# A change to a kernel

A Trainium2 kernel in raw Bass. Each change is traced through the code before it is run; then its result is given, and at the end why.

## The inputs

From the reference program:

~~~python
kernel_name = 'mk_conv_seq_d1_conv_nchw192_8aa788'
_drawn_inputs = setup_inputs
def setup_inputs(seed: int = 0):
    np.random.seed(seed)
    _w = jnp.asarray
    def _rec_inputs():
        import jax
        import jax.numpy as jnp
        _gk = jax.random.key(seed)
        x = -0.0001538 + 1 * jax.random.normal(jax.random.fold_in(_gk, 1), (8, 192, 64, 64), jnp.float32)
        return x
    x = _rec_inputs()
    def _L0_conv_setup():
        import jax, jax.numpy as jnp
        import numpy as np
        LATENT = 96
        RDK = LATENT ** 0.5
        key = jax.random.key(seed)
        k1, k2, k3, k4, k5 = jax.random.split(key, 5)
        B, C, H, W = (8, 192, 64, 64)
        x = jax.random.normal(k1, (B, C, H, W), dtype=jnp.float32)
        Wt = jax.random.normal(k2, (3 * LATENT, C), dtype=jnp.float32) * 0.05
        bt = jax.random.normal(k3, (3 * LATENT,), dtype=jnp.float32) * 0.05
        Wd = jax.random.normal(k4, (C, LATENT), dtype=jnp.float32) * 0.05
        bd = jax.random.normal(k5, (C,), dtype=jnp.float32) * 0.05
        return {'x': x, 'Wt': Wt, 'bt': bt, 'Wd': Wd, 'bd': bd}
    _L0_conv_all = _L0_conv_setup()
    _L0_conv_in = {k: v for k, v in _L0_conv_all.items() if k in ('Wt', 'bt', 'Wd', 'bd', )}
    del _L0_conv_all
    return {
        "x": x,
        "L0_conv_Wt": _L0_conv_in["Wt"],
        "L0_conv_bt": _L0_conv_in["bt"],
        "L0_conv_Wd": _L0_conv_in["Wd"],
        "L0_conv_bd": _L0_conv_in["bd"],
    }
def setup_inputs(seed=0):
    import zlib
    import numpy as np
    out = dict(_drawn_inputs(seed))
    spreads = {}
    factors = {'L0_conv_Wt': 4.226}
    for name, (base, spread) in spreads.items():
        noise = np.random.default_rng([zlib.crc32(name.encode()), seed]).standard_normal(out[name].shape)
        drawn = base * np.exp(spread * noise) if base else spread * noise
        out[name] = jnp.asarray(drawn.astype(out[name].dtype))
    for name, factor in factors.items():
        out[name] = (out[name] * factor).astype(out[name].dtype)
    return out
~~~

## The kernel

This version passes the check below.

~~~python
from contextlib import ExitStack
import concourse.bass as bass
from concourse import mybir
F32 = mybir.dt.float32
F32R = mybir.dt.float32r
ALU = mybir.AluOpType
ACT = mybir.ActivationFunctionType
AX = mybir.AxisListType
def attention_conv_kernel(nc, x, wt, wd, out):
    B, C, N = x.shape
    L = wd.shape[0] - 1
    HALVES = 2
    CH = C // HALVES
    P = 128
    CHUNK = 512
    CHUNKS = N // CHUNK
    QT = N // P
    KT = CHUNK // P
    QB = N // CHUNK
    MAXES = KT * QB
    VG = 4
    MADE = 2 * QB + QT // VG
    SCALE = float(L) ** -0.5
    RING = 4
    SBANKS = 3
    ONES = 4
    LAG = 2
    xh = x.rearrange("b (h c) n -> b c h n", h=HALVES)
    oh = out.rearrange("b (h c) n -> b c h n", h=HALVES)
    ctx = ExitStack()
    with ctx:
        def sb(name, shape, dt=F32):
            return ctx.enter_context(nc.sbuf_tensor(name, shape, dt))
        def bank(name):
            return ctx.enter_context(nc.psum_tensor(name, [P, CHUNK], F32))
        def sem(name):
            return ctx.enter_context(nc.semaphore(name))
        wt_sb = sb("wt_sb", [CH + 1, HALVES, 3 * L])
        wd_sb = sb("wd_sb", [L + 1, C])
        x_sb = sb("x_sb", [CH + 1, HALVES, N])
        q_hi = sb("q_hi", [L + 1, N], F32R)
        q_lo = sb("q_lo", [L, N], F32R)
        k_hi = sb("k_hi", [L + 1, N], F32R)
        k_lo = sb("k_lo", [L, N], F32R)
        v_hi = sb("v_hi", [P, QT, L + 2], F32R)
        v_lo = sb("v_lo", [P, QT, L + 2], F32R)
        k_max = sb("k_max", [L, KT, P], F32R)
        part_max = sb("part_max", [P, KT, QB])
        neg_max = sb("neg_max", [P, KT], F32R)
        p_hi = sb("p_hi", [P, RING, CHUNK], F32R)
        p_lo = sb("p_lo", [P, RING, CHUNK], F32R)
        acc_sb = sb("acc_sb", [L + 1, CHUNK])
        sums = sb("sums", [P, KT])
        inverse = sb("inverse", [P, KT])
        inverse_row = sb("inverse_row", [1, CHUNK])
        inverse_all = sb("inverse_all", [P, CHUNK])
        attended = sb("attended", [L + 1, CHUNK])
        x_res = sb("x_res", [CH, HALVES, CHUNK])
        y_sb = sb("y_sb", [CH, HALVES, CHUNK])
        s_bank = [bank(f"s_bank{i}") for i in range(SBANKS)]
        m_bank = [bank(f"m_bank{i}") for i in range(2)]
        y_bank = [bank(f"y_bank{i}") for i in range(HALVES)]
        acc_bank = bank("acc_bank")
        weights_in = sem("weights_in")
        ones_set = sem("ones_set")
        x_in = [sem(f"x_in{i}") for i in range(QB)]
        made = sem("made")
        hi_done = sem("hi_done")
        lo_done = sem("lo_done")
        k_copied = sem("k_copied")
        max_made = sem("max_made")
        max_taken = sem("max_taken")
        neg_max_done = sem("neg_max_done")
        max_row_in = sem("max_row_in")
        s_made = sem("s_made")
        p_hi_done = sem("p_hi_done")
        p_done = sem("p_done")
        p_lo_done = sem("p_lo_done")
        pv_done = sem("pv_done")
        acc_out = sem("acc_out")
        sums_in = sem("sums_in")
        inverse_done = sem("inverse_done")
        inverse_row_in = sem("inverse_row_in")
        inverse_spread = sem("inverse_spread")
        attended_done = sem("attended_done")
        y_made = sem("y_made")
        x_res_in = sem("x_res_in")
        y_done = sem("y_done")
        y_out = sem("y_out")
        def last_of(n):
            return n * 27 // MAXES
        KINDS = [("k", 0)] + [("q", i) for i in range(QB)] + [("k", i) for i in range(1, QB)] \
            + [("v", g) for g in range(QT // VG)]
        READY = 1 + QB
        AFTER = [[] for _ in KINDS]
        for n in range(MAXES):
            AFTER[READY + n * (MADE - READY) // MAXES].append(n)
        block = ctx.enter_context(nc.Block())
        @block.sync
        def _(sp):
            sp.dma_start(wt_sb[:, :, :], wt).then_inc(weights_in, 16)
            sp.dma_start(wd_sb[:, :], wd).then_inc(weights_in, 16)
            def load_x(b):
                for i in range(QB):
                    s = slice(i * CHUNK, (i + 1) * CHUNK)
                    sp.dma_start(x_sb[0:CH, :, s], xh[b, :, :, s]).then_inc(x_in[i], 16)
            def move_max_row(c, j):
                sp.wait_ge(neg_max_done, c + 1)
                row = k_hi[L:L + 1, bass.ds(j * CHUNK, CHUNK)].rearrange("o (p t) -> o p t", t=KT)
                sp.dma_start(row.bitcast(F32), neg_max[:, :].bitcast(F32)).then_inc(max_row_in, 16)
            def finish(c, b, j):
                sp.wait_ge(y_done, HALVES * c)
                sp.dma_start(x_res[:, :, :], xh[b, :, :, bass.ds(j * CHUNK, CHUNK)]).then_inc(x_res_in, 16)
                sp.wait_ge(acc_out, c + 1)
                sp.dma_start(sums[:, :], acc_sb[0:1, :].rearrange("o (p t) -> o p t", t=KT)).then_inc(sums_in, 16)
                sp.wait_ge(inverse_done, c + 1)
                sp.dma_start(inverse_row[0:1, :].rearrange("o (p t) -> o p t", t=KT), inverse[:, :])\
                    .then_inc(inverse_row_in, 16)
                sp.wait_ge(inverse_row_in, 16 * (c + 1))
                sp.wait_ge(attended_done, c)
                sp.dma_start(inverse_all[:, :], inverse_row[0:1, None, :].to_broadcast([1, P, CHUNK]))\
                    .then_inc(inverse_spread, 16)
            def store(c, b, j):
                sp.wait_ge(y_done, HALVES * (c + 1))
                sp.dma_start(oh[b, :, :, bass.ds(j * CHUNK, CHUNK)], y_sb[:, :, :]).then_inc(y_out, 16)
            def image(b, last=False):
                c = b * CHUNKS
                move_max_row(c, 0)
                if not last:
                    sp.wait_ge(made, MADE * (b + 1))
                    load_x(b + 1)
                move_max_row(c + 1, 1)
                with sp.Fori(1, CHUNKS - 1) as j:
                    finish(c + j - 1, b, j - 1)
                    move_max_row(c + j + 1, j + 1)
                    store(c + j - 1, b, j - 1)
                for j in (CHUNKS - 2, CHUNKS - 1):
                    finish(c + j, b, j)
                    store(c + j, b, j)
            load_x(0)
            with sp.Fori(0, B - 1) as b:
                image(b)
            image(B - 1, last=True)
            sp.wait_ge(y_out, 16 * B * CHUNKS)
        @block.gpsimd
        def _(pool):
            nc.gpsimd.memset(v_hi[:, :, 0:1].bitcast(F32), 1.0).then_inc(ones_set, 1)
            nc.gpsimd.memset(v_lo[:, :, 0:1].bitcast(F32), 0.0).then_inc(ones_set, 1)
            def finish(c):
                pool.wait_ge(inverse_spread, 16 * (c + 1))
                pool.wait_ge(y_made, HALVES * c)
                nc.gpsimd.tensor_tensor(attended[:, :], acc_sb[:, :], inverse_all[0:L + 1, :], ALU.mult)\
                    .then_inc(attended_done, 1)
            with pool.Fori(0, B * CHUNKS) as c:
                finish(c)
        @block.tensor
        def _(pe):
            def max_products(c, ns):
                for n in ns:
                    if n == 0:
                        pe.wait_ge(k_copied, c + 1)
                    if n >= 2:
                        pe.wait_ge(max_taken, MAXES * c + n - 1)
                    kt, qb = n // QB, n % QB
                    nc.tensor.matmul(m_bank[n % 2][:, :], k_max[:, kt, :], q_hi[0:L, qb * CHUNK:(qb + 1) * CHUNK],
                                     start=True, stop=True).then_inc(max_made, 1)
            def make(b):
                for u, (kind, i) in enumerate(KINDS):
                    if u >= SBANKS:
                        pe.wait_ge(lo_done, MADE * b + u - SBANKS + 1)
                    dst = s_bank[u % SBANKS]
                    blocks = [i]
                    if kind != "v" and (kind == "q" or i == 0):
                        pe.wait_ge(x_in[i], 16 * (b + 1))
                    if kind == "v":
                        for t in range(VG):
                            q = (i * VG + t) * P
                            for h in range(HALVES):
                                last = nc.tensor.matmul(dst[:, t * L:(t + 1) * L], x_sb[0:CH + h, h, q:q + P],
                                                        wt_sb[0:CH + h, h, L:2 * L], start=(h == 0), stop=(h == 1))
                    else:
                        o = 0 if kind == "q" else 2 * L
                        for h in range(HALVES):
                            last = nc.tensor.matmul(dst[0:L, :], wt_sb[0:CH + h, h, o:o + L],
                                                    x_sb[0:CH + h, h, i * CHUNK:(i + 1) * CHUNK],
                                                    start=(h == 0), stop=(h == 1))
                    last.then_inc(made, 1)
                    if u == READY:
                        pe.wait_ge(hi_done, MADE * b + READY)
                    max_products(b * CHUNKS, AFTER[u])
            def add_pv(c, t):
                pe.wait_ge(p_lo_done, QT * c + t + 1)
                for i, (v, p) in enumerate(((v_hi, p_hi), (v_lo, p_hi), (v_hi, p_lo))):
                    last = nc.tensor.matmul(acc_bank[0:L + 1, :], v[:, t, 0:L + 1], p[:, t % RING, :],
                                            start=(t == 0 and i == 0), stop=(t == QT - 1 and i == 2))
                last.then_inc(pv_done, 1)
            def project(c):
                pe.wait_ge(attended_done, c + 1)
                pe.wait_ge(y_done, HALVES * c)
                for h in range(HALVES):
                    nc.tensor.matmul(y_bank[h][0:CH, :], wd_sb[:, h * CH:(h + 1) * CH], attended[:, :],
                                     start=True, stop=True).then_inc(y_made, 1)
            def chunk(c, j, first=False, last=False):
                pe.wait_ge(max_row_in, 16 * (c + 1))
                k = bass.ds(j * CHUNK, CHUNK)
                n = 0
                for t in range(QT):
                    q = slice(t * P, (t + 1) * P)
                    dst = s_bank[t % SBANKS][:, :]
                    nc.tensor.matmul(dst, q_hi[:, q], k_hi[:, k], start=True, stop=False)
                    nc.tensor.matmul(dst, q_hi[0:L, q], k_lo[:, k], start=False, stop=False)
                    nc.tensor.matmul(dst, q_lo[:, q], k_hi[0:L, k], start=False, stop=True).then_inc(s_made, 1)
                    if not last:
                        m = n
                        while n < MAXES and last_of(n) == t:
                            n += 1
                        max_products(c + 1, range(m, n))
                    if t == QT - 1 and not first:
                        project(c - 1)
                    if t >= LAG:
                        if t == LAG and not first:
                            pe.wait_ge(acc_out, c)
                        add_pv(c, t - LAG)
                for t in range(QT - LAG, QT):
                    add_pv(c, t)
            pe.wait_ge(weights_in, 32)
            pe.wait_ge(ones_set, ONES)
            with pe.Fori(0, B) as b:
                c = b * CHUNKS
                make(b)
                pe.wait_ge(lo_done, MADE * (b + 1))
                chunk(c, 0, first=True)
                with pe.Fori(1, CHUNKS - 1) as j:
                    chunk(c + j, j)
                chunk(c + CHUNKS - 1, CHUNKS - 1, last=True)
                project(c + CHUNKS - 1)
        @block.scalar
        def _(act):
            def copy_k(c, j):
                act.wait_ge(max_made, MAXES * c)
                src = k_hi[0:L, bass.ds(j * CHUNK, CHUNK)].rearrange("l (p t) -> l t p", t=KT)
                nc.scalar.activation(k_max[:, :, :], src, ACT.Copy).then_inc(k_copied, 1)
            def make_hi(b):
                for u, (kind, i) in enumerate(KINDS):
                    act.wait_ge(made, MADE * b + u + 1)
                    src = s_bank[u % SBANKS]
                    if kind == "v":
                        nc.scalar.activation(v_hi[:, i * VG:(i + 1) * VG, 1:L + 1],
                                             src[:, 0:VG * L].rearrange("p (t l) -> p t l", t=VG), ACT.Copy)\
                            .then_inc(hi_done, 1)
                    else:
                        dst = q_hi if kind == "q" else k_hi
                        nc.scalar.activation(dst[0:L, i * CHUNK:(i + 1) * CHUNK], src[0:L, :], ACT.Copy)\
                            .then_inc(hi_done, 1)
                    if u == 0:
                        act.wait_ge(hi_done, MADE * b + 1)
                        copy_k(b * CHUNKS, 0)
            def chunk(c, first=False):
                for t in range(QT):
                    s = s_bank[t % SBANKS][:, :]
                    act.wait_ge(s_made, QT * c + t + 1)
                    if t >= RING or not first:
                        act.wait_ge(pv_done, QT * c + t - RING + 1)
                    nc.scalar.activation(p_hi[:, t % RING, :], s, ACT.Exp, scale=SCALE).then_inc(p_hi_done, 1)
                    nc.scalar.activation(s, s, ACT.Exp, scale=SCALE).then_inc(p_done, 1)
                act.wait_ge(pv_done, QT * (c + 1))
                act.wait_ge(attended_done, c)
                nc.scalar.activation(acc_sb[:, :], acc_bank[0:L + 1, :], ACT.Copy).then_inc(acc_out, 1)
            with act.Fori(0, B) as b:
                c = b * CHUNKS
                make_hi(b)
                act.wait_ge(hi_done, MADE * (b + 1))
                copy_k(c + 1, 1)
                chunk(c, first=True)
                with act.Fori(1, CHUNKS - 1) as j:
                    copy_k(c + j + 1, j + 1)
                    chunk(c + j)
                chunk(c + CHUNKS - 1)
        @block.vector
        def _(dve):
            def take_max(c, n):
                dve.wait_ge(max_made, MAXES * c + n + 1)
                kt, qb = n // QB, n % QB
                nc.vector.tensor_reduce(part_max[:, kt, qb:qb + 1], m_bank[n % 2][:, :], axis=AX.X, op=ALU.max)\
                    .then_inc(max_taken, 1)
                if n == MAXES - 1:
                    dve.wait_ge(max_taken, MAXES * (c + 1))
                    dve.wait_ge(max_row_in, 16 * c)
                    nc.vector.tensor_reduce(neg_max[:, :], part_max[:, :, :], axis=AX.X, op=ALU.max, negate=True)\
                        .then_inc(neg_max_done, 1)
            def make_lo(b):
                for u, (kind, i) in enumerate(KINDS):
                    dve.wait_ge(hi_done, MADE * b + u + 1)
                    src = s_bank[u % SBANKS]
                    if kind == "v":
                        at = (slice(None), slice(i * VG, (i + 1) * VG), slice(1, L + 1))
                        nc.vector.tensor_tensor(v_lo[at], src[:, 0:VG * L].rearrange("p (t l) -> p t l", t=VG),
                                                v_hi[at], ALU.subtract).then_inc(lo_done, 1)
                    else:
                        hi, lo = (q_hi, q_lo) if kind == "q" else (k_hi, k_lo)
                        at = (slice(0, L), slice(i * CHUNK, (i + 1) * CHUNK))
                        nc.vector.tensor_tensor(lo[at], src[0:L, :], hi[at], ALU.subtract).then_inc(lo_done, 1)
                    for n in AFTER[u]:
                        take_max(b * CHUNKS, n)
            def invert(c):
                dve.wait_ge(sums_in, 16 * (c + 1))
                nc.vector.reciprocal(inverse[:, :], sums[:, :]).then_inc(inverse_done, 1)
            def add_x(c):
                dve.wait_ge(x_res_in, 16 * (c + 1))
                dve.wait_ge(y_out, 16 * c)
                for h in range(HALVES):
                    dve.wait_ge(y_made, HALVES * c + h + 1)
                    nc.vector.tensor_tensor(y_sb[:, h, :], y_bank[h][0:CH, :], x_res[:, h, :], ALU.add)\
                        .then_inc(y_done, 1)
            def chunk(c, first=False, last=False):
                n = 0
                for t in range(QT):
                    if not last:
                        while n < MAXES and last_of(n) == t:
                            take_max(c + 1, n)
                            n += 1
                    dve.wait_ge(p_done, QT * c + t + 1)
                    nc.vector.tensor_tensor(p_lo[:, t % RING, :], s_bank[t % SBANKS][:, :], p_hi[:, t % RING, :],
                                            ALU.subtract).then_inc(p_lo_done, 1)
                    if t == 8 and not first:
                        invert(c - 1)
                if not first:
                    add_x(c - 1)
            nc.vector.memset(x_sb[CH:CH + 1, :, :], 1.0).then_inc(ones_set, 1)
            nc.vector.memset(q_hi[L:L + 1, :].bitcast(F32), 1.0).then_inc(ones_set, 1)
            with dve.Fori(0, B) as b:
                c = b * CHUNKS
                make_lo(b)
                chunk(c, first=True)
                with dve.Fori(1, CHUNKS - 1) as j:
                    chunk(c + j)
                chunk(c + CHUNKS - 1, last=True)
                invert(c + CHUNKS - 1)
                add_x(c + CHUNKS - 1)
def kernel(x, L0_conv_Wt, L0_conv_bt, L0_conv_Wd, L0_conv_bd):
    import numpy as np
    import concourse.bacc as bacc
    from concourse.bass_utils import run_bass_kernel_spmd
    x = np.asarray(x)
    w, bt, wd, bd = (np.asarray(a) for a in (L0_conv_Wt, L0_conv_bt, L0_conv_Wd, L0_conv_bd))
    B, C, H, W = x.shape
    CH = C // 2
    halves = np.ascontiguousarray(w.T).reshape(2, CH, w.shape[0]).transpose(1, 0, 2)
    last = np.stack([np.zeros_like(bt), bt])[None]
    arrays = {
        "x_dram": np.ascontiguousarray(x.reshape(B, C, H * W)),
        "wt_dram": np.ascontiguousarray(np.concatenate([halves, last])),
        "wd_dram": np.ascontiguousarray(np.concatenate([bd[None], wd.T])),
    }
    nc = bacc.Bacc("TRN2", target_bir_lowering=False, num_devices=1)
    args = [nc.dram_tensor(n, a.shape, mybir.dt.from_np(a.dtype), kind="ExternalInput").ap() for n, a in arrays.items()]
    out = nc.dram_tensor("out_dram", arrays["x_dram"].shape, mybir.dt.from_np(x.dtype), kind="ExternalOutput").ap()
    attention_conv_kernel(nc, *args, out)
    r = run_bass_kernel_spmd(nc, [arrays], core_ids=[0])
    return r.results[0]["out_dram"].reshape(B, C, H, W)
~~~

## The check

Each version is built for the chip and then run in the instruction-level simulator with its race detector on. The run must end, and the outputs must be finite and agree with the reference within bounds. A version can fail by a data race, a semaphore race, a deadlock, NaN or inf, wrong values, a read of memory that it has not written, or a refusal by the build. The simulator fills memory that was never written with NaN and refuses most reads of bytes that still belong to an earlier tile.

## Change 1, to the kernel above

~~~diff
--- before.py
+++ after.py
@@ -6,12 +6,14 @@
 ALU = mybir.AluOpType
 ACT = mybir.ActivationFunctionType
 AX = mybir.AxisListType
-def attention_conv_kernel(nc, x, wt, wd, out):
+def attention_conv_kernel(nc, x, wt, bt, wd, out):
     B, C, N = x.shape
     L = wd.shape[0] - 1
+    W3 = 3 * L
+    P = 128
+    R = C - P
     HALVES = 2
     CH = C // HALVES
-    P = 128
     CHUNK = 512
     CHUNKS = N // CHUNK
     QT = N // P
@@ -22,11 +24,22 @@
     MADE = 2 * QB + QT // VG
     SCALE = float(L) ** -0.5
     RING = 4
-    SBANKS = 3
-    ONES = 4
     LAG = 2
-    xh = x.rearrange("b (h c) n -> b c h n", h=HALVES)
-    oh = out.rearrange("b (h c) n -> b c h n", h=HALVES)
+    STAGES = 2
+    INVERT_SLOT = 6
+    SPLIT_SLOT = [4, 26]
+    PROJECT_SLOT = [16, 19]
+    def max_slot(n):
+        return 1 + n * 26 // MAXES
+    MAX_IN_SLOT = [[n for n in range(MAXES) if max_slot(n) == t] for t in range(QT)]
+    KINDS = [("k", 0)] + [("q", i) for i in range(QB)] + [("k", i) for i in range(1, QB)] \
+        + [("v", g) for g in range(QT // VG)]
+    READY = 1 + QB
+    AFTER = [[] for _ in KINDS]
+    for n in range(MAXES):
+        AFTER[READY + 1 + n * (MADE - READY - 4) // MAXES].append(n)
+    y_view = out.rearrange("b (h c) n -> b c h n", h=HALVES)
+    x_view = x.rearrange("b (h c) n -> b c h n", h=HALVES)
     ctx = ExitStack()
     with ctx:
         def sb(name, shape, dt=F32):
@@ -35,9 +48,16 @@
             return ctx.enter_context(nc.psum_tensor(name, [P, CHUNK], F32))
         def sem(name):
             return ctx.enter_context(nc.semaphore(name))
-        wt_sb = sb("wt_sb", [CH + 1, HALVES, 3 * L])
-        wd_sb = sb("wd_sb", [L + 1, C])
-        x_sb = sb("x_sb", [CH + 1, HALVES, N])
+        x_stage = sb("x_stage", [P, STAGES, 2, CHUNK])
+        x_hi = sb("x_hi", [P, 2, N], F32R)
+        x_lo = sb("x_lo", [P, 2, N], F32R)
+        wa_hi = sb("wa_hi", [P, W3], F32R)
+        wa_lo = sb("wa_lo", [P, W3], F32R)
+        wb_mix = sb("wb_mix", [P, W3], F32R)
+        wb_bias = sb("wb_bias", [R + 2, W3], F32R)
+        bias_lo = sb("bias_lo", [R + 2, W3], F32R)
+        wd_hi = sb("wd_hi", [L + 1, C], F32R)
+        wd_lo = sb("wd_lo", [L + 1, C], F32R)
         q_hi = sb("q_hi", [L + 1, N], F32R)
         q_lo = sb("q_lo", [L, N], F32R)
         k_hi = sb("k_hi", [L + 1, N], F32R)
@@ -54,16 +74,27 @@
         inverse = sb("inverse", [P, KT])
         inverse_row = sb("inverse_row", [1, CHUNK])
         inverse_all = sb("inverse_all", [P, CHUNK])
-        attended = sb("attended", [L + 1, CHUNK])
+        att = sb("att", [L + 1, CHUNK])
+        att_hi = sb("att_hi", [L + 1, CHUNK], F32R)
+        att_lo = sb("att_lo", [L + 1, CHUNK], F32R)
         x_res = sb("x_res", [CH, HALVES, CHUNK])
         y_sb = sb("y_sb", [CH, HALVES, CHUNK])
-        s_bank = [bank(f"s_bank{i}") for i in range(SBANKS)]
+        wa_in = x_stage[:, 0, 0, 0:W3]
+        wb_in = x_stage[:, 0, 1, 0:W3]
+        bias_in = x_stage[R:R + 2, 1, 0, 0:W3]
+        wd_in = x_stage[0:L + 1, 1, 1, 0:C]
+        s_bank = [bank(f"s_bank{i}") for i in range(RING)]
         m_bank = [bank(f"m_bank{i}") for i in range(2)]
-        y_bank = [bank(f"y_bank{i}") for i in range(HALVES)]
+        y_bank = bank("y_bank")
         acc_bank = bank("acc_bank")
         weights_in = sem("weights_in")
+        w_hi_done = sem("w_hi_done")
+        w_lo_done = sem("w_lo_done")
+        bias_moved = sem("bias_moved")
         ones_set = sem("ones_set")
-        x_in = [sem(f"x_in{i}") for i in range(QB)]
+        x_in = [sem(f"x_in{i}") for i in range(STAGES)]
+        x_hi_done = sem("x_hi_done")
+        x_lo_done = sem("x_lo_done")
         made = sem("made")
         hi_done = sem("hi_done")
         lo_done = sem("lo_done")
@@ -82,77 +113,119 @@
         inverse_done = sem("inverse_done")
         inverse_row_in = sem("inverse_row_in")
         inverse_spread = sem("inverse_spread")
-        attended_done = sem("attended_done")
+        att_done = sem("att_done")
         y_made = sem("y_made")
         x_res_in = sem("x_res_in")
         y_done = sem("y_done")
         y_out = sem("y_out")
-        def last_of(n):
-            return n * 27 // MAXES
-        KINDS = [("k", 0)] + [("q", i) for i in range(QB)] + [("k", i) for i in range(1, QB)] \
-            + [("v", g) for g in range(QT // VG)]
-        READY = 1 + QB
-        AFTER = [[] for _ in KINDS]
-        for n in range(MAXES):
-            AFTER[READY + n * (MADE - READY) // MAXES].append(n)
+        def cols(j):
+            return bass.ds(j * CHUNK, CHUNK)
+        def x_blocks(c):
+            return QB + c
+        def stage0_loads(blocks):
+            return blocks - QB + QB // STAGES
+        def walk(eng, make, chunk):
+            make(0)
+            chunk(0, 0, 0, first=True)
+            with eng.Fori(0, B - 1) as b:
+                c = b * CHUNKS
+                with eng.Fori(1, CHUNKS - 1) as j:
+                    chunk(c + j, b, j)
+                chunk(c + CHUNKS - 1, b, CHUNKS - 1, last=True)
+                make(b + 1)
+                chunk(c + CHUNKS, b + 1, 0, first=True)
+            c = (B - 1) * CHUNKS
+            with eng.Fori(1, CHUNKS - 1) as j:
+                chunk(c + j, B - 1, j, final=True)
+            chunk(c + CHUNKS - 1, B - 1, CHUNKS - 1, last=True, final=True)
         block = ctx.enter_context(nc.Block())
         @block.sync
         def _(sp):
-            sp.dma_start(wt_sb[:, :, :], wt).then_inc(weights_in, 16)
-            sp.dma_start(wd_sb[:, :], wd).then_inc(weights_in, 16)
-            def load_x(b):
-                for i in range(QB):
-                    s = slice(i * CHUNK, (i + 1) * CHUNK)
-                    sp.dma_start(x_sb[0:CH, :, s], xh[b, :, :, s]).then_inc(x_in[i], 16)
-            def move_max_row(c, j):
+            def load_x(stage, b, j):
+                for dst, c0, c1, part in ((slice(0, R), P, C, 1), (slice(R, P), P, C, 1), (slice(0, P), 0, P, 0)):
+                    sp.dma_start(x_stage[dst, stage, part, :], x[b, c0:c1, cols(j)]).then_inc(x_in[stage], 16)
+            def y_stored(c):
+                sp.wait_ge(y_out, 16 * (c + 1))
+            def move_max_row(c, j, stored=None):
                 sp.wait_ge(neg_max_done, c + 1)
-                row = k_hi[L:L + 1, bass.ds(j * CHUNK, CHUNK)].rearrange("o (p t) -> o p t", t=KT)
+                if stored is not None:
+                    y_stored(stored)
+                row = k_hi[L:L + 1, cols(j)].rearrange("o (p t) -> o p t", t=KT)
                 sp.dma_start(row.bitcast(F32), neg_max[:, :].bitcast(F32)).then_inc(max_row_in, 16)
             def finish(c, b, j):
-                sp.wait_ge(y_done, HALVES * c)
-                sp.dma_start(x_res[:, :, :], xh[b, :, :, bass.ds(j * CHUNK, CHUNK)]).then_inc(x_res_in, 16)
+                sp.dma_start(x_res[:, :, :], x_view[b, :, :, cols(j)]).then_inc(x_res_in, 16)
                 sp.wait_ge(acc_out, c + 1)
                 sp.dma_start(sums[:, :], acc_sb[0:1, :].rearrange("o (p t) -> o p t", t=KT)).then_inc(sums_in, 16)
                 sp.wait_ge(inverse_done, c + 1)
                 sp.dma_start(inverse_row[0:1, :].rearrange("o (p t) -> o p t", t=KT), inverse[:, :])\
                     .then_inc(inverse_row_in, 16)
                 sp.wait_ge(inverse_row_in, 16 * (c + 1))
-                sp.wait_ge(attended_done, c)
                 sp.dma_start(inverse_all[:, :], inverse_row[0:1, None, :].to_broadcast([1, P, CHUNK]))\
                     .then_inc(inverse_spread, 16)
-            def store(c, b, j):
                 sp.wait_ge(y_done, HALVES * (c + 1))
-                sp.dma_start(oh[b, :, :, bass.ds(j * CHUNK, CHUNK)], y_sb[:, :, :]).then_inc(y_out, 16)
-            def image(b, last=False):
-                c = b * CHUNKS
-                move_max_row(c, 0)
-                if not last:
-                    sp.wait_ge(made, MADE * (b + 1))
-                    load_x(b + 1)
-                move_max_row(c + 1, 1)
-                with sp.Fori(1, CHUNKS - 1) as j:
-                    finish(c + j - 1, b, j - 1)
-                    move_max_row(c + j + 1, j + 1)
-                    store(c + j - 1, b, j - 1)
-                for j in (CHUNKS - 2, CHUNKS - 1):
-                    finish(c + j, b, j)
-                    store(c + j, b, j)
-            load_x(0)
-            with sp.Fori(0, B - 1) as b:
-                image(b)
-            image(B - 1, last=True)
-            sp.wait_ge(y_out, 16 * B * CHUNKS)
+                sp.dma_start(y_view[b, :, :, cols(j)], y_sb[:, :, :]).then_inc(y_out, 16)
+            def make(b):
+                if isinstance(b, int):
+                    for j in range(STAGES, QB):
+                        sp.wait_ge(x_lo_done, 2 * (j - STAGES + 1))
+                        load_x(j % STAGES, 0, j)
+                move_max_row(b * CHUNKS, 0)
+            def chunk(c, b, j, first=False, last=False, final=False):
+                if not first and not final:
+                    sp.wait_ge(x_lo_done, 2 * (x_blocks(c) - 1))
+                    load_x(0, b + 1, j)
+                if first:
+                    if not isinstance(c, int):
+                        finish(c - 1, b - 1, CHUNKS - 1)
+                else:
+                    finish(c - 1, b, j - 1)
+                if last and not final:
+                    sp.wait_ge(x_lo_done, 2 * x_blocks(c))
+                    y_stored(c - 1)
+                    load_x(0, b + 1, 0)
+                elif last:
+                    y_stored(c - 1)
+                else:
+                    move_max_row(c + 1, j + 1, None if isinstance(c, int) and c == 0 else c - 1)
+            for src, dst in ((wt[0:P, :], wa_in), (wt[P:C, :], wb_in[0:R, :]), (wt[P:C, :], wb_in[R:P, :]),
+                             (bt.to_broadcast([2, W3]), bias_in), (wd, wd_in)):
+                sp.dma_start(dst, src).then_inc(weights_in, 16)
+            sp.wait_ge(w_lo_done, 4)
+            for j in range(STAGES):
+                load_x(j, 0, j)
+            sp.dma_start(wb_bias[R + 1:R + 2, :].bitcast(F32), bias_lo[R:R + 1, :].bitcast(F32)).then_inc(bias_moved, 16)
+            walk(sp, make, chunk)
+            finish(B * CHUNKS - 1, B - 1, CHUNKS - 1)
         @block.gpsimd
         def _(pool):
+            def split_x(blocks, j, part, rows, stage=0):
+                pool.wait_ge(x_hi_done, blocks)
+                nc.gpsimd.tensor_tensor(x_lo[0:rows, part, cols(j)], x_stage[0:rows, stage, part, :],
+                                        x_hi[0:rows, part, cols(j)], ALU.subtract).then_inc(x_lo_done, 1)
+            def finish(c):
+                pool.wait_ge(inverse_spread, 16 * (c + 1))
+                for dst in (att, att_hi):
+                    nc.gpsimd.tensor_tensor(dst[:, :], acc_sb[:, :], inverse_all[0:L + 1, :], ALU.mult)\
+                        .then_inc(att_done, 1)
+                pool.wait_ge(att_done, 3 * c + 2)
+                nc.gpsimd.tensor_tensor(att_lo[:, :], att[:, :], att_hi[:, :], ALU.subtract).then_inc(att_done, 1)
+            def make(b):
+                if isinstance(b, int):
+                    for j in range(QB):
+                        split_x(j + 1, j, 1, R, stage=j % STAGES)
+            def chunk(c, b, j, first=False, last=False, final=False):
+                if not first and not final:
+                    split_x(x_blocks(c), j, 0, P)
+                    split_x(x_blocks(c), j, 1, R)
+                if not isinstance(c, int) or c > 0:
+                    finish(c - 1)
+                if last and not final:
+                    split_x(x_blocks(c) + 1, 0, 0, P)
+                    split_x(x_blocks(c) + 1, 0, 1, R)
             nc.gpsimd.memset(v_hi[:, :, 0:1].bitcast(F32), 1.0).then_inc(ones_set, 1)
             nc.gpsimd.memset(v_lo[:, :, 0:1].bitcast(F32), 0.0).then_inc(ones_set, 1)
-            def finish(c):
-                pool.wait_ge(inverse_spread, 16 * (c + 1))
-                pool.wait_ge(y_made, HALVES * c)
-                nc.gpsimd.tensor_tensor(attended[:, :], acc_sb[:, :], inverse_all[0:L + 1, :], ALU.mult)\
-                    .then_inc(attended_done, 1)
-            with pool.Fori(0, B * CHUNKS) as c:
-                finish(c)
+            walk(pool, make, chunk)
+            finish(B * CHUNKS - 1)
         @block.tensor
         def _(pe):
             def max_products(c, ns):
@@ -166,84 +239,102 @@
                                      start=True, stop=True).then_inc(max_made, 1)
             def make(b):
                 for u, (kind, i) in enumerate(KINDS):
-                    if u >= SBANKS:
-                        pe.wait_ge(lo_done, MADE * b + u - SBANKS + 1)
-                    dst = s_bank[u % SBANKS]
-                    blocks = [i]
-                    if kind != "v" and (kind == "q" or i == 0):
-                        pe.wait_ge(x_in[i], 16 * (b + 1))
+                    if u >= RING:
+                        pe.wait_ge(lo_done, MADE * b + u - RING + 1)
+                    dst = s_bank[u % RING]
+                    if isinstance(b, int) and (kind == "q" or u == 0):
+                        pe.wait_ge(x_hi_done, i + 1)
+                        pe.wait_ge(x_lo_done, 2 * (i + 1))
+                    elif u == 0:
+                        pe.wait_ge(x_hi_done, QB * (b + 1))
+                        pe.wait_ge(x_lo_done, 2 * QB * (b + 1))
                     if kind == "v":
                         for t in range(VG):
-                            q = (i * VG + t) * P
-                            for h in range(HALVES):
-                                last = nc.tensor.matmul(dst[:, t * L:(t + 1) * L], x_sb[0:CH + h, h, q:q + P],
-                                                        wt_sb[0:CH + h, h, L:2 * L], start=(h == 0), stop=(h == 1))
+                            q = slice((i * VG + t) * P, (i * VG + t + 1) * P)
+                            s = slice(L, 2 * L)
+                            o = dst[:, t * L:(t + 1) * L]
+                            nc.tensor.matmul(o, x_hi[:, 0, q], wa_hi[:, s], start=True, stop=False)
+                            nc.tensor.matmul(o, x_hi[:, 0, q], wa_lo[:, s], start=False, stop=False)
+                            nc.tensor.matmul(o, x_lo[:, 0, q], wa_hi[:, s], start=False, stop=False)
+                            nc.tensor.matmul(o, x_hi[:, 1, q], wb_mix[:, s], start=False, stop=False)
+                            last = nc.tensor.matmul(o, x_lo[0:R + 2, 1, q], wb_bias[:, s], start=False, stop=True)
                     else:
-                        o = 0 if kind == "q" else 2 * L
-                        for h in range(HALVES):
-                            last = nc.tensor.matmul(dst[0:L, :], wt_sb[0:CH + h, h, o:o + L],
-                                                    x_sb[0:CH + h, h, i * CHUNK:(i + 1) * CHUNK],
-                                                    start=(h == 0), stop=(h == 1))
+                        s = slice(0, L) if kind == "q" else slice(2 * L, 3 * L)
+                        m = slice(i * CHUNK, (i + 1) * CHUNK)
+                        o = dst[0:L, :]
+                        nc.tensor.matmul(o, wa_hi[:, s], x_hi[:, 0, m], start=True, stop=False)
+                        nc.tensor.matmul(o, wa_lo[:, s], x_hi[:, 0, m], start=False, stop=False)
+                        nc.tensor.matmul(o, wa_hi[:, s], x_lo[:, 0, m], start=False, stop=False)
+                        nc.tensor.matmul(o, wb_mix[:, s], x_hi[:, 1, m], start=False, stop=False)
+                        last = nc.tensor.matmul(o, wb_bias[:, s], x_lo[0:R + 2, 1, m], start=False, stop=True)
                     last.then_inc(made, 1)
                     if u == READY:
                         pe.wait_ge(hi_done, MADE * b + READY)
                     max_products(b * CHUNKS, AFTER[u])
+                pe.wait_ge(lo_done, MADE * (b + 1))
             def add_pv(c, t):
                 pe.wait_ge(p_lo_done, QT * c + t + 1)
                 for i, (v, p) in enumerate(((v_hi, p_hi), (v_lo, p_hi), (v_hi, p_lo))):
                     last = nc.tensor.matmul(acc_bank[0:L + 1, :], v[:, t, 0:L + 1], p[:, t % RING, :],
                                             start=(t == 0 and i == 0), stop=(t == QT - 1 and i == 2))
                 last.then_inc(pv_done, 1)
-            def project(c):
-                pe.wait_ge(attended_done, c + 1)
-                pe.wait_ge(y_done, HALVES * c)
-                for h in range(HALVES):
-                    nc.tensor.matmul(y_bank[h][0:CH, :], wd_sb[:, h * CH:(h + 1) * CH], attended[:, :],
-                                     start=True, stop=True).then_inc(y_made, 1)
-            def chunk(c, j, first=False, last=False):
+            def project(c, h):
+                if h == 0:
+                    pe.wait_ge(att_done, 3 * (c + 1))
+                else:
+                    pe.wait_ge(y_done, HALVES * c + h)
+                s = slice(h * CH, (h + 1) * CH)
+                nc.tensor.matmul(y_bank[0:CH, :], wd_hi[:, s], att_hi[:, :], start=True, stop=False)
+                nc.tensor.matmul(y_bank[0:CH, :], wd_lo[:, s], att_hi[:, :], start=False, stop=False)
+                nc.tensor.matmul(y_bank[0:CH, :], wd_hi[:, s], att_lo[:, :], start=False, stop=True)\
+                    .then_inc(y_made, 1)
+            def chunk(c, b, j, first=False, last=False, final=False):
+                start = isinstance(c, int) and c == 0
                 pe.wait_ge(max_row_in, 16 * (c + 1))
-                k = bass.ds(j * CHUNK, CHUNK)
-                n = 0
                 for t in range(QT):
                     q = slice(t * P, (t + 1) * P)
-                    dst = s_bank[t % SBANKS][:, :]
-                    nc.tensor.matmul(dst, q_hi[:, q], k_hi[:, k], start=True, stop=False)
-                    nc.tensor.matmul(dst, q_hi[0:L, q], k_lo[:, k], start=False, stop=False)
-                    nc.tensor.matmul(dst, q_lo[:, q], k_hi[0:L, k], start=False, stop=True).then_inc(s_made, 1)
+                    dst = s_bank[t % RING][:, :]
+                    nc.tensor.matmul(dst, q_hi[:, q], k_hi[:, cols(j)], start=True, stop=False)
+                    nc.tensor.matmul(dst, q_hi[0:L, q], k_lo[:, cols(j)], start=False, stop=False)
+                    nc.tensor.matmul(dst, q_lo[:, q], k_hi[0:L, cols(j)], start=False, stop=True).then_inc(s_made, 1)
                     if not last:
-                        m = n
-                        while n < MAXES and last_of(n) == t:
-                            n += 1
-                        max_products(c + 1, range(m, n))
-                    if t == QT - 1 and not first:
-                        project(c - 1)
+                        max_products(c + 1, MAX_IN_SLOT[t])
+                    if t in PROJECT_SLOT and not start:
+                        project(c - 1, PROJECT_SLOT.index(t))
                     if t >= LAG:
-                        if t == LAG and not first:
+                        if t == LAG and not start:
                             pe.wait_ge(acc_out, c)
                         add_pv(c, t - LAG)
-                for t in range(QT - LAG, QT):
-                    add_pv(c, t)
-            pe.wait_ge(weights_in, 32)
-            pe.wait_ge(ones_set, ONES)
-            with pe.Fori(0, B) as b:
-                c = b * CHUNKS
-                make(b)
-                pe.wait_ge(lo_done, MADE * (b + 1))
-                chunk(c, 0, first=True)
-                with pe.Fori(1, CHUNKS - 1) as j:
-                    chunk(c + j, j)
-                chunk(c + CHUNKS - 1, CHUNKS - 1, last=True)
-                project(c + CHUNKS - 1)
+                    elif not first:
+                        add_pv(c - 1, t - LAG + QT)
+                if last:
+                    for t in range(QT - LAG, QT):
+                        add_pv(c, t)
+            pe.wait_ge(w_lo_done, 4)
+            pe.wait_ge(w_hi_done, 4)
+            pe.wait_ge(bias_moved, 16)
+            pe.wait_ge(ones_set, 4)
+            walk(pe, make, chunk)
+            for h in range(HALVES):
+                project(B * CHUNKS - 1, h)
         @block.scalar
         def _(act):
+            def split_x(j, loads, stage=0):
+                act.wait_ge(x_in[stage], 48 * loads)
+                nc.scalar.activation(x_hi[:, :, cols(j)], x_stage[:, stage, :, :], ACT.Copy).then_inc(x_hi_done, 1)
             def copy_k(c, j):
-                act.wait_ge(max_made, MAXES * c)
-                src = k_hi[0:L, bass.ds(j * CHUNK, CHUNK)].rearrange("l (p t) -> l t p", t=KT)
+                src = k_hi[0:L, cols(j)].rearrange("l (p t) -> l t p", t=KT)
                 nc.scalar.activation(k_max[:, :, :], src, ACT.Copy).then_inc(k_copied, 1)
-            def make_hi(b):
+            def store_acc(c):
+                act.wait_ge(pv_done, QT * (c + 1))
+                nc.scalar.activation(acc_sb[:, :], acc_bank[0:L + 1, :], ACT.Copy).then_inc(acc_out, 1)
+            def make(b):
                 for u, (kind, i) in enumerate(KINDS):
+                    if isinstance(b, int) and (kind == "q" or u == 0):
+                        if u != 1:
+                            split_x(i, i // STAGES + 1, i % STAGES)
                     act.wait_ge(made, MADE * b + u + 1)
-                    src = s_bank[u % SBANKS]
+                    src = s_bank[u % RING]
                     if kind == "v":
                         nc.scalar.activation(v_hi[:, i * VG:(i + 1) * VG, 1:L + 1],
                                              src[:, 0:VG * L].rearrange("p (t l) -> p t l", t=VG), ACT.Copy)\
@@ -255,27 +346,33 @@
                     if u == 0:
                         act.wait_ge(hi_done, MADE * b + 1)
                         copy_k(b * CHUNKS, 0)
-            def chunk(c, first=False):
+            def chunk(c, b, j, first=False, last=False, final=False):
+                if not last:
+                    act.wait_ge(hi_done, MADE * (b + 1))
+                    act.wait_ge(max_made, MAXES * (c + 1))
+                    copy_k(c + 1, j + 1)
                 for t in range(QT):
-                    s = s_bank[t % SBANKS][:, :]
+                    s = s_bank[t % RING][:, :]
                     act.wait_ge(s_made, QT * c + t + 1)
                     if t >= RING or not first:
                         act.wait_ge(pv_done, QT * c + t - RING + 1)
                     nc.scalar.activation(p_hi[:, t % RING, :], s, ACT.Exp, scale=SCALE).then_inc(p_hi_done, 1)
                     nc.scalar.activation(s, s, ACT.Exp, scale=SCALE).then_inc(p_done, 1)
-                act.wait_ge(pv_done, QT * (c + 1))
-                act.wait_ge(attended_done, c)
-                nc.scalar.activation(acc_sb[:, :], acc_bank[0:L + 1, :], ACT.Copy).then_inc(acc_out, 1)
-            with act.Fori(0, B) as b:
-                c = b * CHUNKS
-                make_hi(b)
-                act.wait_ge(hi_done, MADE * (b + 1))
-                copy_k(c + 1, 1)
-                chunk(c, first=True)
-                with act.Fori(1, CHUNKS - 1) as j:
-                    copy_k(c + j + 1, j + 1)
-                    chunk(c + j)
-                chunk(c + CHUNKS - 1)
+                    if t == LAG - 1 and not first:
+                        store_acc(c - 1)
+                    if t == SPLIT_SLOT[0] and not first and not final:
+                        split_x(j, stage0_loads(x_blocks(c)))
+                    if t == SPLIT_SLOT[1] and last and not final:
+                        split_x(0, stage0_loads(x_blocks(c) + 1))
+                if last:
+                    store_acc(c)
+            act.wait_ge(weights_in, 80)
+            nc.scalar.activation(wa_hi[:, :], wa_in, ACT.Copy).then_inc(w_hi_done, 1)
+            nc.scalar.activation(wb_mix[:, :], wb_in, ACT.Copy).then_inc(w_hi_done, 1)
+            nc.scalar.activation(wb_bias[0:R, :], wb_in[0:R, :], ACT.Copy)
+            nc.scalar.activation(wb_bias[R:R + 2, :], bias_in, ACT.Copy).then_inc(w_hi_done, 1)
+            nc.scalar.activation(wd_hi[:, :], wd_in, ACT.Copy).then_inc(w_hi_done, 1)
+            walk(act, make, chunk)
         @block.vector
         def _(dve):
             def take_max(c, n):
@@ -285,13 +382,20 @@
                     .then_inc(max_taken, 1)
                 if n == MAXES - 1:
                     dve.wait_ge(max_taken, MAXES * (c + 1))
-                    dve.wait_ge(max_row_in, 16 * c)
+                    if not (isinstance(c, int) and c == 0):
+                        dve.wait_ge(max_row_in, 16 * c)
                     nc.vector.tensor_reduce(neg_max[:, :], part_max[:, :, :], axis=AX.X, op=ALU.max, negate=True)\
                         .then_inc(neg_max_done, 1)
-            def make_lo(b):
+            def make(b):
                 for u, (kind, i) in enumerate(KINDS):
+                    if isinstance(b, int) and (kind == "q" or u == 0):
+                        if u != 1:
+                            dve.wait_ge(x_hi_done, i + 1)
+                            at = (slice(None), 0, slice(i * CHUNK, (i + 1) * CHUNK))
+                            nc.vector.tensor_tensor(x_lo[at], x_stage[:, i % STAGES, 0, :], x_hi[at], ALU.subtract)\
+                                .then_inc(x_lo_done, 1)
                     dve.wait_ge(hi_done, MADE * b + u + 1)
-                    src = s_bank[u % SBANKS]
+                    src = s_bank[u % RING]
                     if kind == "v":
                         at = (slice(None), slice(i * VG, (i + 1) * VG), slice(1, L + 1))
                         nc.vector.tensor_tensor(v_lo[at], src[:, 0:VG * L].rearrange("p (t l) -> p t l", t=VG),
@@ -305,38 +409,37 @@
             def invert(c):
                 dve.wait_ge(sums_in, 16 * (c + 1))
                 nc.vector.reciprocal(inverse[:, :], sums[:, :]).then_inc(inverse_done, 1)
-            def add_x(c):
-                dve.wait_ge(x_res_in, 16 * (c + 1))
-                dve.wait_ge(y_out, 16 * c)
-                for h in range(HALVES):
-                    dve.wait_ge(y_made, HALVES * c + h + 1)
-                    nc.vector.tensor_tensor(y_sb[:, h, :], y_bank[h][0:CH, :], x_res[:, h, :], ALU.add)\
-                        .then_inc(y_done, 1)
-            def chunk(c, first=False, last=False):
-                n = 0
+            def add_x(c, h):
+                if h == 0:
+                    dve.wait_ge(x_res_in, 16 * (c + 1))
+                dve.wait_ge(y_made, HALVES * c + h + 1)
+                nc.vector.tensor_tensor(y_sb[:, h, :], y_bank[0:CH, :], x_res[:, h, :], ALU.add).then_inc(y_done, 1)
+            def chunk(c, b, j, first=False, last=False, final=False):
+                start = isinstance(c, int) and c == 0
                 for t in range(QT):
                     if not last:
-                        while n < MAXES and last_of(n) == t:
+                        for n in MAX_IN_SLOT[t]:
                             take_max(c + 1, n)
-                            n += 1
                     dve.wait_ge(p_done, QT * c + t + 1)
-                    nc.vector.tensor_tensor(p_lo[:, t % RING, :], s_bank[t % SBANKS][:, :], p_hi[:, t % RING, :],
+                    nc.vector.tensor_tensor(p_lo[:, t % RING, :], s_bank[t % RING][:, :], p_hi[:, t % RING, :],
                                             ALU.subtract).then_inc(p_lo_done, 1)
-                    if t == 8 and not first:
-                        invert(c - 1)
-                if not first:
-                    add_x(c - 1)
-            nc.vector.memset(x_sb[CH:CH + 1, :, :], 1.0).then_inc(ones_set, 1)
+                    if not start:
+                        if t == INVERT_SLOT:
+                            invert(c - 1)
+                        if t in PROJECT_SLOT:
+                            add_x(c - 1, PROJECT_SLOT.index(t))
+            nc.vector.memset(x_lo[R:R + 2, 1, :].bitcast(F32), 1.0).then_inc(ones_set, 1)
             nc.vector.memset(q_hi[L:L + 1, :].bitcast(F32), 1.0).then_inc(ones_set, 1)
-            with dve.Fori(0, B) as b:
-                c = b * CHUNKS
-                make_lo(b)
-                chunk(c, first=True)
-                with dve.Fori(1, CHUNKS - 1) as j:
-                    chunk(c + j)
-                chunk(c + CHUNKS - 1, last=True)
-                invert(c + CHUNKS - 1)
-                add_x(c + CHUNKS - 1)
+            dve.wait_ge(w_hi_done, 4)
+            nc.vector.tensor_tensor(wa_lo[:, :], wa_in, wa_hi[:, :], ALU.subtract).then_inc(w_lo_done, 1)
+            nc.vector.tensor_tensor(wb_mix[R:P, :], wb_in[R:P, :], wb_mix[R:P, :], ALU.subtract).then_inc(w_lo_done, 1)
+            nc.vector.tensor_tensor(bias_lo[R:R + 2, :], bias_in, wb_bias[R:R + 2, :], ALU.subtract)\
+                .then_inc(w_lo_done, 1)
+            nc.vector.tensor_tensor(wd_lo[:, :], wd_in, wd_hi[:, :], ALU.subtract).then_inc(w_lo_done, 1)
+            walk(dve, make, chunk)
+            invert(B * CHUNKS - 1)
+            for h in range(HALVES):
+                add_x(B * CHUNKS - 1, h)
 def kernel(x, L0_conv_Wt, L0_conv_bt, L0_conv_Wd, L0_conv_bd):
     import numpy as np
     import concourse.bacc as bacc
@@ -344,12 +447,10 @@
     x = np.asarray(x)
     w, bt, wd, bd = (np.asarray(a) for a in (L0_conv_Wt, L0_conv_bt, L0_conv_Wd, L0_conv_bd))
     B, C, H, W = x.shape
-    CH = C // 2
-    halves = np.ascontiguousarray(w.T).reshape(2, CH, w.shape[0]).transpose(1, 0, 2)
-    last = np.stack([np.zeros_like(bt), bt])[None]
     arrays = {
         "x_dram": np.ascontiguousarray(x.reshape(B, C, H * W)),
-        "wt_dram": np.ascontiguousarray(np.concatenate([halves, last])),
+        "wt_dram": np.ascontiguousarray(w.T),
+        "bt_dram": np.ascontiguousarray(bt[None]),
         "wd_dram": np.ascontiguousarray(np.concatenate([bd[None], wd.T])),
     }
     nc = bacc.Bacc("TRN2", target_bir_lowering=False, num_devices=1)
~~~

### Trace

1. The hunks in diff order.
- Signature and constants: `bt` is added; W3=288, R=64, STAGES=2, RING=4 replaces SBANKS, and slot lists and a new AFTER appear.
- Buffers: `x_stage`, `x_hi/x_lo`, split weights, `att/att_hi/att_lo`. PSUM becomes four `s_bank`, two `m_bank`, one `y_bank` and `acc_bank`.
- Semaphores: `w_hi_done`, `w_lo_done`, `bias_moved`, `x_hi_done`, `x_lo_done`, `att_done`; `x_in` falls to two.
- `walk`: one loop schedule for all engines.
- SP: staged loads; `finish` includes the store; `y_stored` waits; the last `y_out` wait goes.
- Pool: x splits and three attended products.
- PE: five-matmul projections, pv carried over chunks, project at slots 16 and 19.
- ACT: weight and x splits, `store_acc` at slot 1.
- DVE: weight splits, `add_x` at slots 16 and 19; the `y_out` wait goes.
- Host: plain transposed weights and `bt`.

2. Space, in bytes per partition. `x_stage` 8192, `x_hi`+`x_lo` 65536, five weight tiles of 1152 = 5760, two `wd` tiles 1536, q/k 65536, v 25088, `k_max` 2048, `part_max`+`neg_max` 144, p 16384, `acc_sb` 2048, sums+inverse 32, inverse row and all 4096, three att 6144, `x_res`+`y_sb` 8192. The sum is 210736. The Trainium skill's SBUF page gives 224 KiB less 16 KiB of scratch, 212992. It fits by about 2,000. PSUM is 4+2+1+1 = 8 banks exactly.

3. Weight staging. Five DMAs give 80, and ACT waits 80. `wb_in` rows 0:64 and 64:128 both hold w rows 128:192. `wb_mix` is hi everywhere, then DVE makes rows 64:128 lo. `wb_bias` holds hi rows 0:63 and the bias hi at 64 and 65. `bias_lo[64]` then goes by DMA to row 65, after `w_lo_done` 4, so DVE has already read row 65. With `x_lo` rows 64:66 of part 1 set to 1.0, the five matmuls form hi·hi, hi·lo and lo·hi for both parts, plus both bias parts. The algebra is right. Operands with 66 partitions start at 0, and the 64-start operands share a quadrant.

4. `wb_bias[0:R, :]` is copied with no increment. Does PE see it? PE waits `w_hi_done` 4, raised by later ACT instructions; the PSUM page calls the ScalarE queue strict FIFO, and the carried-over `p_done` wait also covers the earlier `p_hi` write. It closes. Overwriting the stage waits for `w_lo_done` 4, which follows all ACT and DVE reads.

5. `x_lo_done` has two incrementers in make(0). Could Pool's blocks 0 and 1 alone give 2? ACT does `split_x(1)` only at u=2, after made≥2, and PE raised made 1 only after `x_lo_done` 2. With only `x_hi(0)` done, Pool can add just one, so 2 needs DVE as well. For block 1, `x_hi(2)` follows made 3, which follows value 4. The same holds up to block 7, so SP's `2*(j-STAGES+1)` means what it says.

6. Later blocks. Chunk 1: x_blocks=9, SP waits 16, loads stage 0, ACT waits 48*5 (four initial loads on stage 0 plus one), Pool adds two. Chunk 7 loads block 15 and then block 16 (j=0), after `x_lo_done` 30. PE at make(1) waits 16 and 32: matching. Chunk 9 has x_blocks 17 and waits 32. `x_hi` columns are rewritten only in chunks whose make has ended, seen by ACT through `s_made`.

7. Score banks. At t, PE writes bank t%4; step t-1 waited for `p_lo_done` of t-3, so t-4 is finished. At chunk start, t=2 needs (c-1,30), waited for at t=0, and t=3 needs (c-1,31), waited for at t=1. A `last` chunk drains 30 and 31 itself, so make starts on free banks. `p_hi` slot reuse waits for pv(t-4), issued by PE at step t-2, so no cycle.

8. `acc_bank`. ACT at t=1 of chunk c waits pv_done 32c; PE issued (c-1,31) at its t=1. PE waits acc_out≥c before add_pv(c,0) at t=2. After a `last` chunk acc_out is already c. `acc_sb` reuse lost its attended wait: pv_done 32c lies behind PE's project(c-2) at slot 16 of chunk c-1, which waited att_done 3(c-1). Closed by that wait, the sums DMA being in the same chain.

9. `y_sb` lost DVE's `y_out` wait. SP in chunk c finishes c-1, then `y_stored(c-1)` before moving row c+1. PE waits for that row before project(c), so add_x(c) follows the store of c-1. For `last`, y_stored precedes make's row move. For chunk 63 the wait precedes finish(63)'s x_res load, which DVE awaits. Chunk 0 has nothing stored and passes None.

10. `y_bank` is now single. project h=1 waits `y_done` 2c+1, the DVE read of h=0. project(c,0) waits att_done, behind inverse_spread, behind SP's `y_done` 2c in the previous finish. That wait also protects `x_res`, `inverse_all` and the att buffers. Pool's own wait 3c+2 covers att and att_hi before the subtraction, meeting the GPSIMD page's warning that program order does not join the cores.

11. Cycle test inside a middle chunk. SP: load, x_res, acc_out (ACT t=1), sums, inverse (DVE slot 6), spread, y_done (slots 16, 19), row c+1 (neg_max after slot 1+31*26//32=26). ACT slot 4 needs the load, issued first. Pool splits, then finishes; neither waits for a later SP step. In the `last` chunk ACT slot 26 needs block 16, loaded after y_done at slot 19. Nothing circles.

12. Maxima. AFTER indices run 10 to 10+10=20, below 24. Hi of u 0..8 is awaited at u=9. Chunk n=0 is at slot 1, waiting k_copied c+2; ACT first waited for max_made 32(c+1), so `k_max` is free. m_bank at n=0,1 is free because max_row_in c+1 follows the prior neg_max. In make, copy_k's removed max_made wait is covered: products for chunk 8b-1 precede the s_made values ACT already saw.

13. The end. The last store is no longer awaited by SP. No later access touches `y_sb` or `out`, and the store is already issued; whether block exit waits for it is not printed. No competing access results.

14. Forecast: no fault survived. The riskiest access is add_x writing `y_sb` without its own store wait, closed by `y_stored(stored)` ahead of the row DMA. Residual doubt lies in the margin of about 2,000 bytes and the unawaited last store. A pass is expected.

Verdict before the run: it passes the check (chance of passing: 79 in 100).

### Result

The version failed with a semaphore race.

~~~text
SemaphoreRace: The program ends on core 0 but no engine of the core is ordered after these semaphore increments. Wait for each on core 0 before the program ends (a plain Pool drain also waits for Pool's own DMAs):
  semaphore $131 y_out: SP (I-322) (incremented it to 1024)
~~~

## Trying a fix

The message says that nothing is ordered after SP's increment of `y_out` to 1024. Chunks 0 to 63 each store once, in SP's `finish`, and each store adds 16, so the increment named is that of `finish(B * CHUNKS - 1, B - 1, CHUNKS - 1)`. The highest count that `y_stored` awaits is for chunk 62, 16 * 63 = 1008. Change 1 deleted SP's closing `sp.wait_ge(y_out, 16 * B * CHUNKS)` and also DVE's `y_out` wait. Step 13 saw the store left unawaited but judged it harmless. A repair has to await 1024 before the program ends. SP issued the store and has nothing left to do, so the wait belongs directly after the last `finish`. Every other DMA semaphore has its final count awaited by some engine.

~~~diff
--- before.py
+++ after.py
@@ -197,4 +197,5 @@
             walk(sp, make, chunk)
             finish(B * CHUNKS - 1, B - 1, CHUNKS - 1)
+            y_stored(B * CHUNKS - 1)
         @block.gpsimd
         def _(pool):
~~~

`y_stored(B * CHUNKS - 1)` waits for 16 * 64 = 1024, which the 64 stores reach exactly, so SP ends after the last increment. No engine waits for a later SP step, so no deadlock arises, and no space is added. The failing run had reached the end of the program and listed only `y_out`. What remains is a comparison of values that the message may have hidden; the split products and both bias parts trace correctly, so a pass is likely. Chance of passing: 94 in 100.

The patched version passed the check.

The run confirms that the wait added at SP's end satisfies the check and that the outputs agree with the reference; the patched version was not run on a chip. The patch cures the fault: a real wait now orders the last store before SP ends. It adds no order inside the chunks and gives up no part of the change.

## Why change 1 failed

The rule comes from the message: a DMA's semaphore increment must be ordered before the program's end, whether or not anything later touches the data. Before the change the deleted `sp.wait_ge(y_out, 16 * B * CHUNKS)` supplied that order. The new calls `y_stored(c - 1)` always trail by one chunk, so they guard reuse of `y_sb` but cannot cover the store issued after `walk`.

On a chip, the DMA page ties landed data only to the full completion increment, so nothing in the failing version guarantees that the last output block has landed at its end. Whether the runtime drains DMA queues before reporting completion is not settled by the code or a skill page; not run.

The trace in hindsight. Step 13 went wrong. It saw the place, "The last store is no longer awaited by SP", then closed it with "No later access touches `y_sb` or `out`", assuming that only a competing access could make a failure. The check names a semaphore race as a fault of its own beside a data race, and this one needs no competing access. Comparing the largest wait left on `y_out` with its final value would have shown the fault before the run, and the patched version makes the two equal. Step 14 carried the point as mere doubt, and its "no fault survived" is false.

Step 8 says `acc_sb` reuse is closed through project(c-2), which covers the attended products of c-2. That is the right one, since `store_acc(c-1)` overwrites the sums of c-2. Its remark on the sums DMA holds through `inverse_done`. Step 5's "2 needs DVE as well" also holds, since the second Pool split waits for `x_hi_done` 2.

To carry over. When a change moves or removes waits on a DMA's semaphore, compare the largest value any engine waits for with the final value incremented; some engine must be ordered after the last store's full increment before the program ends.
